# A change to a kernel

A Trainium2 kernel in Tile for eight cores. Each change is traced through the code before it is run; then its result is given, and at the end why.

## The inputs

From the reference program:

~~~python
kernel_name = 'mk_prb_d1_jaxref_r4_38bd3c'
_drawn_inputs = setup_float32
def setup_float32(seed: int=0):
    np.random.seed(seed)
    _w = jnp.asarray
    def _L0_attn_setup():
        import jax, jax.numpy as jnp
        import numpy as np
        K_FACTOR = 0.5
        key = jax.random.key(0)
        k1, k2, k3, k4 = jax.random.split(key, 4)
        B, S, H, I = (1, 512, 1024, 2752)
        x = jax.random.normal(k1, (B, S, H), dtype=jnp.float32)
        w_gate = jax.random.normal(k2, (I, H), dtype=jnp.float32) * 0.02
        w_up = jax.random.normal(k3, (I, H), dtype=jnp.float32) * 0.02
        w_down = jax.random.normal(k4, (H, I), dtype=jnp.float32) * 0.02
        return {'x': x, 'w_gate': w_gate, 'w_up': w_up, 'w_down': w_down}
    _L0_attn_in = _L0_attn_setup()
    def _L0_ffn_setup():
        import jax, jax.numpy as jnp
        import numpy as np
        HID, INT, LAT, NE, K = (1024, 2048, 512, 8, 2)
        LN_EPS = 1e-05
        def _layernorm(x, gamma, beta):
            mu = jnp.mean(x, axis=-1, keepdims=True)
            var = jnp.var(x, axis=-1, keepdims=True)
            return (x - mu) * jax.lax.rsqrt(var + LN_EPS) * gamma + beta
        key = jax.random.key(0)
        ks = jax.random.split(key, 8)
        s = lambda d: 1.0 / np.sqrt(d)
        return {'hidden_states': jax.random.normal(ks[0], (4, 512, HID), jnp.float32), 'gate_w': jax.random.normal(ks[1], (HID, NE), jnp.float32) * s(HID), 'up_w': jax.random.normal(ks[2], (HID, INT), jnp.float32) * s(HID), 'down_w': jax.random.normal(ks[3], (INT, HID), jnp.float32) * s(INT), 'fc1_w': jax.random.normal(ks[4], (HID, LAT), jnp.float32) * s(HID), 'fc2_w': jax.random.normal(ks[5], (LAT, HID), jnp.float32) * s(LAT), 'expert_w': jax.random.normal(ks[6], (LAT, LAT), jnp.float32), 'ln_gamma': jnp.ones((HID,), jnp.float32), 'ln_beta': jnp.zeros((HID,), jnp.float32)}
    _L0_ffn_in = _L0_ffn_setup()
    _d = {'L0_attn_x': _L0_attn_in['x'], 'L0_attn_w_gate': _L0_attn_in['w_gate'], 'L0_attn_w_up': _L0_attn_in['w_up'], 'L0_attn_w_down': _L0_attn_in['w_down'], 'L0_ffn_gate_w': _L0_ffn_in['gate_w'], 'L0_ffn_up_w': _L0_ffn_in['up_w'], 'L0_ffn_down_w': _L0_ffn_in['down_w'], 'L0_ffn_fc1_w': _L0_ffn_in['fc1_w'], 'L0_ffn_fc2_w': _L0_ffn_in['fc2_w'], 'L0_ffn_expert_w': _L0_ffn_in['expert_w'], 'L0_ffn_ln_gamma': _L0_ffn_in['ln_gamma'], 'L0_ffn_ln_beta': _L0_ffn_in['ln_beta']}
    _x0 = _d['L0_attn_x']
    _d['L0_attn_x'] = jax.random.normal(jax.random.fold_in(jax.random.key(0), 1), (4, 512, 1024), dtype=_x0.dtype)
    del _x0
    return _d
def setup_float32(seed=0):
    import zlib
    import numpy as np
    out = dict(_drawn_inputs(seed))
    spreads = {'L0_ffn_ln_gamma': (1.0, 0.2), 'L0_ffn_ln_beta': (0.0, 0.1)}
    factors = {}
    for name, (base, spread) in spreads.items():
        noise = np.random.default_rng([zlib.crc32(name.encode()), seed]).standard_normal(out[name].shape)
        drawn = base * np.exp(spread * noise) if base else spread * noise
        out[name] = jnp.asarray(drawn.astype(out[name].dtype))
    for name, factor in factors.items():
        out[name] = (out[name] * factor).astype(out[name].dtype)
    return out
def setup_inputs():
    return {k: jnp.asarray(v).astype(jnp.bfloat16) for k, v in setup_float32(0).items()}
~~~

## The kernel

This version passes the check below.

~~~python
from concourse import mybir
import concourse.bass as bass
from concourse.libnrt import PhysicalAddress, get_dma_mask_from_physical, logical_to_physical_core_id
AF = mybir.ActivationFunctionType
ALU = mybir.AluOpType
BF = mybir.dt.bfloat16
F32 = mybir.dt.float32
I16 = mybir.dt.int16
KB = 1024
I_DIM = 2752
NCH = 22
KEEP0 = 1376
FIRST, SECOND = 1, 0
PARTS = (
    (FIRST, 0, 512, 0),
    (FIRST, 512, 512, 1),
    (SECOND, 0, 256, 2),
    (SECOND, 256, 256, 3),
    (SECOND, 512, 256, 4),
    (SECOND, 768, 128, 5),
    (SECOND, 896, 64, 5),
    (SECOND, 960, 64, 5),
)
STORES = (
    (FIRST, 0, 512),
    (FIRST, 512, 512),
    (SECOND, 0, 256),
    (SECOND, 256, 256),
    (SECOND, 512, 256),
    (SECOND, 768, 256),
)
NCHUNKS = [(0, 256), (256, 256), (512, 512), (1024, 512), (1536, 512), (2048, 512), (2560, 192)]
GP = [(0, 256), (256, 256), (512, 512), (1024, 512), (1536, 512), (2048, 512), (2560, 192)]
DP = [(0, 8), (8, 15), (15, 22)]
UP = [(0, 256), (256, 512), (768, 512), (1280, 512), (1792, 512), (2304, 448)]
NWARM = 41
GROUPS = [list(range(8))]
def input_shard_spec():
    a8 = ("core_a", "core_b", "hbm")
    return {
        "L0_attn_x": (("core_a", "core_b"), "hbm", None),
        "L0_attn_w_gate": (None, a8),
        "L0_attn_w_up": (None, a8),
        "L0_attn_w_down": (a8, None),
        "L0_ffn_fc1_w": (a8, None),
    }
def kernel(tc, ins, outs):
    nc = tc.nc
    x_d = ins["L0_attn_x"][0, :, :].rearrange("(t p) h -> p t h", p=128)
    with tc.sbuf_pool(name="arena", bufs=1) as ar, tc.sbuf_pool(name="small", bufs=1) as sm, tc.psum_pool(
        name="mm", bufs=8
    ) as pm, tc.manual_schedule():
        gT = ar.tile([128, 8, I_DIM + 8], BF, name="gT", offset=0)
        dT = ar.tile([128, 8, NCH, 128], BF, name="dT", offset=0)
        uT = ar.tile([128, 8, I_DIM], BF, name="uT", offset=44 * KB)
        fin = ar.tile([128, 2, 8, 1024], BF, name="fin", offset=44 * KB)
        y = ar.tile([128, 2, 1024], F32, name="y", offset=76 * KB)
        xb = ar.tile([128, 2, 1024], BF, name="xb", offset=84 * KB)
        upw = ar.tile([128, 8, 2048], BF, name="upw", offset=88 * KB)
        dnw = ar.tile([128, 16, 1024], BF, name="dnw", offset=88 * KB)
        fold = ar.tile([128, 8, 512], BF, name="fold", offset=56 * KB)
        fold_r = ar.tile([128, 512], BF, name="fold_r", offset=64 * KB)
        fc2 = ar.tile([128, 4, 1024], BF, name="fc2", offset=48 * KB)
        sfd = ar.tile([128, 2 * NCH + 5, 128], BF, name="sfd", offset=128 * KB)
        sT = sfd[:, 0 : 2 * NCH, :].rearrange("p (t c) f -> p t c f", t=2)
        f_T = sfd[:, 2 * NCH : 2 * NCH + 4, :]
        S0 = 128 * KB + 256 * (2 * NCH + 5)
        W5 = 5632
        AB = 2 * I_DIM
        s_f = ar.tile([128, NCH * 128 + 640], BF, name="s1", offset=S0 + W5)
        s_t = [ar.tile([128, NCH * 128], BF, name="s0", offset=S0), s_f]
        rl = ar.tile([128, 2, 512], BF, name="rl", offset=S0 + 1 * W5)
        S0 += 1280
        ab = [ar.tile([128, I_DIM], BF, name="ab%d" % t, offset=S0 + 2 * W5 + t * AB) for t in range(2)]
        pT = ar.tile([128, NCH, 256], BF, name="pT", offset=S0 + 2 * W5 + 2 * AB)
        junk = [ar.tile([128, I_DIM], BF, name="junk%d" % t, offset=S0 + 4 * W5 + (2 + t) * AB) for t in range(2)]
        gam = ar.tile([128, 1024], BF, name="gam", offset=124 * KB)
        bet = ar.tile([128, 1024], BF, name="bet", offset=126 * KB)
        g_T = ar.tile([128, I_DIM], BF, name="g_T", offset=S0 + 4 * W5 + 3 * AB)
        u_T = ar.tile([128, I_DIM], BF, name="u_T", offset=S0 + 4 * W5 + 4 * AB)
        d_T = ar.tile([128, NCH, 128], BF, name="d_T", offset=S0 + 4 * W5 + 4 * AB)
        R0 = S0 + 5 * W5 + 4 * AB
        xT = ar.tile([128, 8, 256], BF, name="xT", offset=R0)
        hT = ar.tile([128, 16, 256], BF, name="hT", offset=R0 + 4 * KB)
        exw = ar.tile([128, 4, 512], BF, name="exw", offset=R0 + 12 * KB)
        eo = ar.tile([128, 4, 256], BF, name="eo", offset=R0 + 12 * KB)
        x1 = ar.tile([128, 2, 1024], BF, name="x1", offset=120 * KB)
        xn = ar.tile([128, 2, 1024], BF, name="xn", offset=S0 + 2 * W5 + AB)
        idn = sm.tile([128, 128], BF, name="idn")
        ones = sm.tile([128, 128], BF, name="ones")
        G0 = S0 + 4 * W5 + 2 * AB
        diag = ar.tile([128, 128], BF, name="diag", offset=G0)
        thrB = [ar.tile([128, 128], BF, name="thrB%d" % t, offset=G0 + 256 * (t + 1)) for t in range(2)]
        mhalf = sm.tile([128, 1], F32, name="mhalf")
        st = sm.tile([128, 2, 2, 6], F32, name="st")
        mv = sm.tile([128, 2, 2], F32, name="mv")
        rstd = sm.tile([128, 2], F32, name="rstd")
        lg = sm.tile([128, 2, 8], F32, name="lg")
        t8 = sm.tile([128, 2, 8], F32, name="t8")
        rw = sm.tile([128, 2], F32, name="rw")
        cand = sm.tile([128, 1], F32, name="cand")
        cnt = sm.tile([128, 1], F32, name="cnt")
        okb = sm.tile([128, 1], F32, name="okb")
        eps = sm.tile([128, 1], F32, name="eps")
        nb = sm.tile([128, 1], F32, name="nb")
        asum = sm.tile([128, 1], F32, name="asum")
        q = sm.tile([128, 1], F32, name="q")
        scr = sm.tile([128, 16], BF, name="scr")
        thr = [sm.tile([128, 1], I16, name="thr%d" % t) for t in range(2)]
        def after(first, load):
            tc.add_manual_dep(
                load.ins,
                first.ins.name,
                mybir.DependencyInfo(mybir.DependencyClass.Sync, mybir.DependencyReason.DATA),
                reason="behind the exchange",
            )
        upw_d = ins["L0_ffn_up_w"][:, :].rearrange("(c p) f -> p c f", p=128)
        def upw_load(lo, n):
            return nc.sync.dma_start(out=upw[:, :, lo : lo + n], in_=upw_d[:, :, lo : lo + n])
        for t in range(2):
            for h in range(2):
                nc.sync.dma_start(out=x1[:, t, 512 * h : 512 * h + 512], in_=x_d[:, t, 512 * h : 512 * h + 512])
        upw_load(0, 256)
        upw_load(256, 256)
        upw_load(512, 512)
        nc.sync.dma_start_transpose(out=g_T[:, None, :], in_=ins["L0_attn_w_gate"][:, :])
        upw_load(1024, 256)
        upw_load(1280, 256)
        def mm_tile():
            return pm.tile([128, 512], F32, name="mmp")
        def tr_tile():
            return pm.tile([128, 8, 128], BF, name="mmp")
        nc.gpsimd.memset(ones[:], 1.0)
        nc.gpsimd.memset(idn[:], 0.0)
        nc.gpsimd.affine_select(
            out=idn[:], in_=idn[:], pattern=[[-1, 128]], compare_op=ALU.not_equal, fill=1.0, base=0, channel_multiplier=1
        )
        nc.gpsimd.memset(mhalf[:], -0.5)
        nc.gpsimd.memset(pT[0:64, 21, :], 0.0)
        nc.vector.memset(eps[:], 1e-5)
        nc.vector.memset(cand[:], 16384.0)
        nc.vector.memset(nb[:], 0.5 - 16384.0)
        def bn(src, t, c):
            nc.vector.bn_stats(out=st[:, t, c, :], in_=src[:, t, 512 * c : 512 * c + 512])
        def ln_scale(t, act=False):
            nc.vector.bn_aggr(out=mv[:, t, :], in_=st[:, t, :, :])
            r = rstd[:, t : t + 1]
            if act:
                nc.scalar.activation(out=r, in_=mv[:, t, 1:2], func=AF.Sqrt, bias=eps[:], scale=1.0)
                if t == 0:
                    bn(x1, 1, 0)
                nc.vector.reciprocal(r, r)
            else:
                nc.gpsimd.tensor_scalar(out=r, in0=mv[:, t, 1:2], scalar1=1e-5, scalar2=None, op0=ALU.add)
                nc.gpsimd.tensor_tensor(out=r, in0=r, in1=mhalf[:], op=ALU.pow)
        def ln_norm(dst, src, t, lo=0, hi=1024, op1=ALU.mult):
            nc.vector.tensor_scalar(
                out=dst[:, t, lo:hi],
                in0=src[:, t, lo:hi],
                scalar1=mv[:, t, 0:1],
                scalar2=rstd[:, t : t + 1],
                op0=ALU.subtract,
                op1=op1,
            )
        warm = mm_tile()
        for i in range(NWARM):
            nc.tensor.matmul(warm[:, 0:128], lhsT=ones[:], rhs=ones[:], start=(i == 0), stop=(i == NWARM - 1))
        def x_transpose(t, h):
            tp = tr_tile()
            for c in range(4):
                k = 128 * (4 * h + c)
                nc.tensor.transpose(tp[:, c, :], xn[:, t, k : k + 128], idn[:])
            ev = nc.vector.tensor_copy if h else nc.scalar.copy
            ev(out=xT[:, 4 * h : 4 * h + 4, 128 * t : 128 * t + 128], in_=tp[:, 0:4, :])
        bn(x1, 0, 0)
        bn(x1, 0, 1)
        ln_scale(0, True)
        ln_norm(xn, x1, 0, 0, 512)
        ln_norm(xn, x1, 0, 512, 1024)
        bn(x1, 1, 1)
        for h in range(2):
            x_transpose(0, h)
        ln_scale(1, True)
        ln_norm(xn, x1, 1, 0, 512)
        ln_norm(xn, x1, 1, 512, 1024)
        def gcast(cc, k, dst, src, o, n):
            inc = cc.remote_dma_broadcast_einops(
                dst[:, :, o : o + n], src[:, o : o + n], remote_sem=cc.sems[k], repeat="R p f -> S p R f"
            )
            cc.wait_inc(cc.sems[k], inc, acquire=[dst[:, :, o : o + n]])
        with tc.collective(replica_groups=GROUPS, shared_outs=[gT[:, :, 0:I_DIM]], sems=len(GP)) as cc:
            for i, (o, n) in enumerate(GP):
                gcast(cc, i, gT, g_T, o, n)
        g_in = nc.gpsimd.tensor_copy(out=scr[:, 0:11], in_=gT[:, 0, 0:I_DIM:256])
        def up_mm(ps, j, b, lo, n):
            i = 2 * j + b
            for c in range(8):
                nc.tensor.matmul(
                    ps[:, 256 * b + lo : 256 * b + lo + n],
                    lhsT=upw[:, c, 128 * i : 128 * i + 128],
                    rhs=xT[:, c, lo : lo + n],
                    start=(c == 0),
                    stop=(c == 7),
                )
        def up_out(ps, j):
            a = nc.scalar.activation(out=rl[:, j % 2, :], in_=ps[:], func=AF.Relu)
            nc.vector.tensor_tensor(
                out=hT[:, 2 * j : 2 * j + 2, :].rearrange("p a b -> p (a b)"), in0=ps[:], in1=rl[:, j % 2, :], op=ALU.mult
            )
            return a
        early = [mm_tile() for j in range(2)]
        for lo in range(0, 256, 128):
            for j in range(2):
                for b in range(2):
                    if (lo, j, b) == (0, 1, 1):
                        x_transpose(1, 0)
                        x_transpose(1, 1)
                    up_mm(early[j], j, b, lo, 128)
        for j in range(2):
            up_out(early[j], j)
        for j in range(2, 8):
            ps = mm_tile()
            for b in range(2):
                up_mm(ps, j, b, 0, 256)
            a = up_out(ps, j)
            if j == 2:
                after(a, upw_load(1536, 256))
                upw_load(1792, 256)
                nc.sync.dma_start(
                    out=gT[:, :, I_DIM : I_DIM + 8], in_=ins["L0_ffn_gate_w"][:, :].rearrange("(c p) f -> p c f", p=128)
                )
        def proj(t, w, o, n):
            ps = mm_tile()
            for c in range(8):
                nc.tensor.matmul(
                    ps[:, 0:n],
                    lhsT=xT[:, c, 128 * t : 128 * t + 128],
                    rhs=w[:, c, o : o + n],
                    start=(c == 0),
                    stop=(c == 7),
                )
            return ps
        def gate(t, k):
            o, n = NCHUNKS[k]
            ps = proj(t, gT, o, n if n > 192 else 200)
            if n == 192:
                nc.vector.tensor_copy(out=lg[:, t, :], in_=ps[:, 192:200])
            for lo, m, at in ((0, n, o),) if n > 192 else ((0, 128, o), (64, 128, o + 128)):
                a = nc.scalar.activation(out=s_t[t][:, at : at + m], in_=ps[:, lo : lo + m], func=AF.Silu)
            for at, m, to in ((o, n, o),) if n > 192 else ((o, 128, o), (o + 192, 64, o + 128)):
                nc.vector.tensor_scalar(
                    out=ab[t][:, to : to + m].bitcast(I16),
                    in0=s_t[t][:, at : at + m].bitcast(I16),
                    scalar1=0x7FFF,
                    scalar2=None,
                    op0=ALU.bitwise_and,
                )
            return a
        def d_search(t):
            bit = 16384
            while bit >= 1:
                nc.vector.tensor_scalar(
                    out=junk[0][:].bitcast(I16),
                    in0=ab[t][:].bitcast(I16),
                    scalar1=cand[:],
                    scalar2=None,
                    op0=ALU.is_lt,
                    op1=ALU.add,
                    accum_out=cnt[:],
                )
                nc.vector.tensor_scalar(
                    out=okb[:], in0=cnt[:], scalar1=float(KEEP0), scalar2=float(bit), op0=ALU.is_le, op1=ALU.mult
                )
                last = bit == 1
                nc.vector.scalar_tensor_tensor(
                    out=thr[t][:] if last else cand[:],
                    in0=okb[:],
                    scalar=-1.0 if last else -bit / 2.0,
                    in1=cand[:],
                    op0=ALU.add,
                    op1=ALU.add,
                )
                bit //= 2
                yield
        def a_search(t):
            bit = 16384
            while bit >= 1:
                nc.scalar.activation(
                    out=junk[1][:], in_=ab[t][:].bitcast(I16), func=AF.Sign, bias=nb[:], scale=1.0, accum_out=asum[:]
                )
                nc.scalar.activation(out=q[:], in_=asum[:], func=AF.Sign, bias=1.0, scale=1.0)
                if bit > 1:
                    nc.scalar.activation(out=nb[:], in_=q[:], func=AF.Identity, bias=nb[:], scale=-bit / 2.0)
                bit //= 2
                yield
        ds, as_ = d_search(FIRST), a_search(SECOND)
        def dstep(n=1):
            for _ in range(n):
                next(ds, None)
        def astep(n=1):
            for _ in range(n):
                next(as_, None)
        for k in range(3):
            sent = gate(SECOND, k)
            gate(FIRST, k)
        for k in range(3, 7):
            gate(SECOND, k)
        astep()
        gate(FIRST, 3)
        astep()
        gate(FIRST, 4)
        gate(FIRST, 5)
        gate(FIRST, 6)
        def after_u(load):
            after(u_in, load)
        dnw_d = ins["L0_ffn_down_w"][:, :].rearrange("(c p) f -> p c f", p=128)
        def dnw_load(i):
            return nc.sync.dma_start(out=dnw[:, 4 * i : 4 * i + 4, :], in_=dnw_d[:, 4 * i : 4 * i + 4, :])
        after(sent, dnw_load(0))
        after(g_in, nc.sync.dma_start_transpose(out=u_T[:, None, :], in_=ins["L0_attn_w_up"][:, :]))
        nc.sync.dma_start(out=exw[:], in_=ins["L0_ffn_expert_w"][:, :].rearrange("(c p) f -> p c f", p=128))
        nc.sync.dma_start(out=s_f[:, 2816:3328], in_=ins["L0_ffn_fc1_w"][:, :])
        nc.sync.dma_start(out=s_f[:, 3328:3456], in_=ins["L0_attn_w_down"][:, 2624:2752])
        with tc.collective(replica_groups=GROUPS, shared_outs=[uT[:]], sems=len(UP)) as cc:
            for i, (o, n) in enumerate(UP):
                gcast(cc, i, uT, u_T, o, n)
        u_in = nc.gpsimd.tensor_copy(out=scr[:, 0:6], in_=uT[:, 0, 200:I_DIM:500])
        for jj in range(11):
            ps = mm_tile()
            for b in range(2):
                i = 2 * jj + b
                col = 128 * i if i < 21 else I_DIM - 128
                for c in range(8):
                    nc.tensor.matmul(
                        ps[:, 256 * b : 256 * b + 256],
                        lhsT=uT[:, c, col : col + 128],
                        rhs=xT[:, c, :],
                        start=(c == 0),
                        stop=(c == 7),
                    )
            if jj < 10:
                ev = nc.scalar.copy(out=pT[:, 2 * jj : 2 * jj + 2, :].rearrange("p a b -> p (a b)"), in_=ps[:])
                if jj == 2:
                    after(ev, dnw_load(1))
                    after_u(nc.sync.dma_start_transpose(out=sfd[:, NCH:, :], in_=s_f[:]))
                    after_u(nc.sync.dma_start_transpose(out=d_T[:, 0:21, :], in_=ins["L0_attn_w_down"][:, 0:2688]))
                    after_u(nc.sync.dma_start_transpose(out=sT[:, SECOND, :, :], in_=s_t[SECOND][:]))
                    nc.gpsimd.tensor_copy(out=d_T[:, 21, :], in_=sfd[:, 2 * NCH + 4, :])
                    for i in range(2, 4):
                        dnw_load(i)
            else:
                nc.scalar.copy(out=pT[:, 20, :], in_=ps[:, 0:256])
                u_out = nc.scalar.copy(out=pT[64:128, 21, :], in_=ps[64:128, 256:512])
            if jj % 2:
                astep()
        ps = mm_tile()
        for k in range(4):
            nc.tensor.matmul(ps[:], lhsT=f_T[:, k, :], rhs=exw[:, k, :], start=(k == 0), stop=(k == 3))
        fold_out = nc.scalar.copy(out=fold_r[:], in_=ps[:])
        with tc.collective(replica_groups=GROUPS, shared_outs=[dT[:], fold[:]], sems=len(DP) + 1) as cc:
            inc = cc.remote_dma_broadcast_einops(
                fold[:], fold_r[:], remote_sem=cc.sems[len(DP)], repeat="R p f -> S p R f"
            )
            cc.wait_inc(cc.sems[len(DP)], inc, acquire=[fold[:]])
            def latent(src, w, dst, kk, j):
                ps = mm_tile()
                for b in range(2):
                    m = 2 * j + b
                    for c in range(kk):
                        nc.tensor.matmul(
                            ps[:, 256 * b : 256 * b + 256],
                            lhsT=w[:, c, 128 * m : 128 * m + 128],
                            rhs=src[:, c, :],
                            start=(c == 0),
                            stop=(c == kk - 1),
                        )
                nc.vector.tensor_copy(out=dst[:, 2 * j : 2 * j + 2, :].rearrange("p a b -> p (a b)"), in_=ps[:])
            for load in (
                nc.sync.dma_start(out=fc2[:], in_=ins["L0_ffn_fc2_w"][:, :].rearrange("(c p) f -> p c f", p=128)),
                nc.sync.dma_start(out=gam[:], in_=ins["L0_ffn_ln_gamma"][:].partition_broadcast(128)),
                nc.sync.dma_start(out=bet[:], in_=ins["L0_ffn_ln_beta"][:].partition_broadcast(128)),
            ):
                after(fold_out, load)
            astep()
            dstep(15)
            def on_diag(t):
                nc.vector.tensor_tensor(
                    out=diag[:], in0=idn[:], in1=thr[t][:].bitcast(BF).to_broadcast([128, 128]), op=ALU.mult
                )
            on_diag(FIRST)
            for t in range(2):
                nc.vector.max(out=t8[:, t, :], in_=lg[:, t, :])
                nc.vector.tensor_tensor(out=rw[:, t : t + 1], in0=t8[:, t, 0:1], in1=t8[:, t, 1:2], op=ALU.add)
            def ffn_down(pss, t, c0, c1):
                for c in range(c0, c1):
                    for hh in range(2):
                        m = nc.tensor.matmul(
                            pss[hh][:],
                            lhsT=hT[:, c, 128 * t : 128 * t + 128],
                            rhs=dnw[:, c, 512 * hh : 512 * hh + 512],
                            start=(c == 0),
                            stop=(c == 15),
                        )
                return m
            def shared_out(pss, t):
                ev = nc.scalar.copy if t == FIRST else nc.vector.tensor_copy
                for hh in range(2):
                    ev(out=y[:, t, 512 * hh : 512 * hh + 512], in_=pss[hh][:])
            def routed(t):
                for hh in range(2):
                    ps = mm_tile()
                    for c in range(4):
                        nc.tensor.matmul(
                            ps[:],
                            lhsT=eo[:, c, 128 * t : 128 * t + 128],
                            rhs=fc2[:, c, 512 * hh : 512 * hh + 512],
                            start=(c == 0),
                            stop=(c == 3),
                        )
                    sl = slice(512 * hh, 512 * hh + 512)
                    nc.vector.scalar_tensor_tensor(
                        out=y[:, t, sl], in0=ps[:], scalar=rw[:, t : t + 1], in1=y[:, t, sl], op0=ALU.mult, op1=ALU.add
                    )
            def signed(t):
                nc.vector.tensor_tensor(
                    out=pT[:, :, 128 * t : 128 * t + 128],
                    in0=pT[:, :, 128 * t : 128 * t + 128],
                    in1=sT[:, t, :, :],
                    op=ALU.mult,
                )
                sb = sT[:, t, :, :].bitcast(I16)
                nc.vector.tensor_scalar(out=sb, in0=sb, scalar1=0x7FFF, scalar2=None, op0=ALU.bitwise_and)
            def spread(t):
                ps = mm_tile()
                nc.tensor.matmul(ps[:, 0:128], lhsT=ones[:], rhs=diag[:], start=True, stop=True)
                return ps
            def mask(t, ps):
                nc.vector.tensor_copy(out=thrB[t][:], in_=ps[:, 0:128])
                for lo, hi in ((0, 6), (6, 14), (14, 22)):
                    m = sT[:, t, lo:hi, :]
                    p = pT[:, lo:hi, 128 * t : 128 * t + 128]
                    nc.vector.tensor_tensor(
                        out=m, in0=m, in1=thrB[t][:, None, :].to_broadcast([128, hi - lo, 128]), op=ALU.is_ge
                    )
                    nc.vector.tensor_tensor(out=p, in0=p, in1=m, op=ALU.mult)
            def ln_in(t):
                bn(y, t, 0)
                bn(y, t, 1)
                ln_scale(t)
            def ln_out(t):
                nc.gpsimd.tensor_tensor(out=y[:, t, :], in0=y[:, t, :], in1=gam[:], op=ALU.mult)
                nc.gpsimd.tensor_tensor(out=y[:, t, :], in0=y[:, t, :], in1=xb[:, t, :], op=ALU.add)
            def ln_all(t):
                for a, b, op0, op1 in (
                    (mv[:, t, 0:1], gam[:], ALU.subtract, ALU.mult),
                    (rstd[:, t : t + 1], xb[:, t, :], ALU.mult, ALU.add),
                ):
                    nc.vector.scalar_tensor_tensor(
                        out=y[:, t, :], in0=y[:, t, :], scalar=a, in1=b, op0=op0, op1=op1
                    )
            signed(FIRST)
            def d_piece(i, first):
                lo, hi = DP[i]
                inc = cc.remote_dma_broadcast_einops(
                    dT[:, :, lo:hi, :].rearrange("p r c f -> p r (c f)"),
                    d_T[:, lo:hi, :].rearrange("p c f -> p (c f)"),
                    remote_sem=cc.sems[i],
                    repeat="R p f -> S p R f",
                )
                after(first, cc.last_trigger)
                cc.wait_inc(cc.sems[i], inc, acquire=[dT[:, :, lo:hi, :]])
            astep(3)
            sh = [[mm_tile() for hh in range(2)] for t in range(2)]
            m = ffn_down(sh[FIRST], FIRST, 0, 8)
            d_piece(0, fold_out)
            ffn_down(sh[SECOND], SECOND, 0, 8)
            m = ffn_down(sh[FIRST], FIRST, 8, 16)
            for i in range(1, len(DP)):
                d_piece(i, fold_out)
            for t in range(2):
                nc.gpsimd.tensor_tensor(out=xb[:, t, :], in0=bet[:], in1=x1[:, t, :], op=ALU.add)
            tps = spread(FIRST)
            signed(SECOND)
            mask(FIRST, tps)
            shared_out(sh[FIRST], FIRST)
            ffn_down(sh[SECOND], SECOND, 8, 12)
            latent(xT, fold, eo, 8, 0)
            latent(xT, fold, eo, 8, 1)
            ffn_down(sh[SECOND], SECOND, 12, 16)
            shared_out(sh[SECOND], SECOND)
            astep(15)
        routed(FIRST)
        ln_in(FIRST)
        routed(SECOND)
        ln_norm(y, y, FIRST)
        ln_out(FIRST)
        ln_in(SECOND)
        nc.vector.scalar_tensor_tensor(
            out=thr[SECOND][:], in0=q[:], scalar=0.5, in1=nb[:], op0=ALU.mult, op1=ALU.subtract
        )
        on_diag(SECOND)
        o_d = outs[0].rearrange("a b h -> (a b) h").rearrange("(r t p) h -> p t r h", t=2, p=128)
        def down(parts):
            pss = [mm_tile() for i in parts]
            both = [(c, k) for c in range(12) for k in range(len(parts))]
            rest = [(c, k) for k in range(len(parts)) for c in range(12, NCH)]
            for c, k in both + rest:
                i, ps = parts[k], pss[k]
                if (i, c) == (0, 9):
                    tps = spread(SECOND)
                    mask(SECOND, tps)
                t, lo, n, _ = PARTS[i]
                nc.tensor.matmul(
                    ps[:, 0:n],
                    lhsT=pT[:, c, 128 * t : 128 * t + 128],
                    rhs=dT[:, lo // 128 : -(-(lo + n) // 128), c, lo % 128 : lo % 128 + min(n, 128)],
                    start=(c == 0),
                    stop=(c == NCH - 1),
                )
            for i, ps in zip(parts, pss):
                t, lo, n, _ = PARTS[i]
                sl = slice(lo, lo + n)
                nc.vector.tensor_tensor(out=fin[:, t, 0, sl], in0=ps[:, 0:n], in1=y[:, t, sl], op=ALU.add)
        with tc.collective(replica_groups=GROUPS, shared_outs=[fin[:, :, 1:8, :]], sems=len(STORES)) as cc:
            down((0, 1))
            ln_all(SECOND)
            for i in range(2, len(PARTS)):
                down((i,))
            for arm in tc.SwitchCoreId([mybir.EngineType.Pool, mybir.EngineType.SP], n=512):
                rank = arm.logical % 8
                first = arm.logical - rank
                phys = [logical_to_physical_core_id(first + r, arm.node_id_4, trn_type="TRN2") for r in range(8)]
                masks = [get_dma_mask_from_physical(p, phys[0]) for p in phys]
                if rank == 0:
                    cc.wait_entry_barrier(synchronizes=[fin[:, :, 1:8, :]])
                to = PhysicalAddress.from_phys(phys[0])
                for k, (t, lo, n) in enumerate(STORES):
                    if rank == 0:
                        sl = slice(lo, lo + n)
                        sent = sum(1 for p in PARTS if p[3] == k)
                        cc.wait_inc(
                            cc.sems[k], sent * sum(m.bit_count() for m in masks[1:]), acquire=[fin[:, t, 1:8, sl]]
                        )
                        nc.sync.dma_start(out=o_d[:, t, :, sl], in_=fin[:, t, :, sl])
                for t, lo, n, k in PARTS:
                    if rank != 0:
                        sl = slice(lo, lo + n)
                        cc.remote_dma(
                            fin[:, t, rank, sl],
                            fin[:, t, 0, sl],
                            remote_sem=cc.sems[k],
                            pid=to.pnc,
                            routing_id=to.rid,
                            dma_engine_mask=masks[rank],
                        )
~~~

## The check

Each version is built for the chip and then run in the instruction-level simulator with its race detector on. The run must end, and the outputs must be finite and agree with the reference within bounds. A version can fail by a data race, a semaphore race, a deadlock, NaN or inf, wrong values, a read of memory that it has not written, or a refusal by the build. The simulator fills memory that was never written with NaN and refuses most reads of bytes that still belong to an earlier tile. Tile gives a tile its slot at its first write; tiles of one tag take their slots in the order in which the code first writes them, while other ready work may be reordered; a deadlock over slots is found when the kernel is built.

## Change 1, to the kernel above

~~~diff
--- before.py
+++ after.py
@@ -32,7 +32,7 @@
 NCHUNKS = [(0, 256), (256, 256), (512, 512), (1024, 512), (1536, 512), (2048, 512), (2560, 192)]
 GP = [(0, 256), (256, 256), (512, 512), (1024, 512), (1536, 512), (2048, 512), (2560, 192)]
 DP = [(0, 8), (8, 15), (15, 22)]
-UP = [(0, 256), (256, 512), (768, 512), (1280, 512), (1792, 512), (2304, 448)]
+UP = [(2560, 192), (0, 256), (256, 512), (768, 512), (1280, 512), (1792, 512), (2304, 256)]
 NWARM = 41
 GROUPS = [list(range(8))]
 def input_shard_spec():
@@ -55,22 +55,24 @@
         uT = ar.tile([128, 8, I_DIM], BF, name="uT", offset=44 * KB)
         fin = ar.tile([128, 2, 8, 1024], BF, name="fin", offset=44 * KB)
         y = ar.tile([128, 2, 1024], F32, name="y", offset=76 * KB)
-        xb = ar.tile([128, 2, 1024], BF, name="xb", offset=84 * KB)
         upw = ar.tile([128, 8, 2048], BF, name="upw", offset=88 * KB)
         dnw = ar.tile([128, 16, 1024], BF, name="dnw", offset=88 * KB)
         fold = ar.tile([128, 8, 512], BF, name="fold", offset=56 * KB)
         fold_r = ar.tile([128, 512], BF, name="fold_r", offset=64 * KB)
         fc2 = ar.tile([128, 4, 1024], BF, name="fc2", offset=48 * KB)
-        sfd = ar.tile([128, 2 * NCH + 5, 128], BF, name="sfd", offset=128 * KB)
-        sT = sfd[:, 0 : 2 * NCH, :].rearrange("p (t c) f -> p t c f", t=2)
-        f_T = sfd[:, 2 * NCH : 2 * NCH + 4, :]
-        S0 = 128 * KB + 256 * (2 * NCH + 5)
+        sfd = ar.tile([128, 2 * NCH + 7, 128], BF, name="sfd", offset=128 * KB)
+        SO = (0, NCH + 1)
+        sT = [sfd[:, o : o + NCH, :] for o in SO]
+        f_T = sfd[:, 2 * NCH + 1 : 2 * NCH + 5, :]
+        S0 = 128 * KB + 256 * (2 * NCH + 7)
         W5 = 5632
         AB = 2 * I_DIM
-        s_f = ar.tile([128, NCH * 128 + 640], BF, name="s1", offset=S0 + W5)
-        s_t = [ar.tile([128, NCH * 128], BF, name="s0", offset=S0), s_f]
-        rl = ar.tile([128, 2, 512], BF, name="rl", offset=S0 + 1 * W5)
-        S0 += 1280
+        s_s = ar.tile([128, NCH * 128 + 128], BF, name="s0", offset=S0)
+        s_f = ar.tile([128, NCH * 128 + 768], BF, name="s1", offset=S0 + W5 + 256)
+        s_t = [s_s, s_f]
+        u_x = [s_s[:, 2816:2944], s_f[:, 3456:3584]]
+        rl = ar.tile([128, 2, 512], BF, name="rl", offset=S0 + W5 + 256)
+        S0 += 256 + 1536
         ab = [ar.tile([128, I_DIM], BF, name="ab%d" % t, offset=S0 + 2 * W5 + t * AB) for t in range(2)]
         pT = ar.tile([128, NCH, 256], BF, name="pT", offset=S0 + 2 * W5 + 2 * AB)
         junk = [ar.tile([128, I_DIM], BF, name="junk%d" % t, offset=S0 + 4 * W5 + (2 + t) * AB) for t in range(2)]
@@ -82,8 +84,8 @@
         R0 = S0 + 5 * W5 + 4 * AB
         xT = ar.tile([128, 8, 256], BF, name="xT", offset=R0)
         hT = ar.tile([128, 16, 256], BF, name="hT", offset=R0 + 4 * KB)
-        exw = ar.tile([128, 4, 512], BF, name="exw", offset=R0 + 12 * KB)
-        eo = ar.tile([128, 4, 256], BF, name="eo", offset=R0 + 12 * KB)
+        exw = ar.tile([128, 4, 512], BF, name="exw", offset=116 * KB)
+        eo = ar.tile([128, 4, 256], BF, name="eo", offset=84 * KB)
         x1 = ar.tile([128, 2, 1024], BF, name="x1", offset=120 * KB)
         xn = ar.tile([128, 2, 1024], BF, name="xn", offset=S0 + 2 * W5 + AB)
         idn = sm.tile([128, 128], BF, name="idn")
@@ -321,36 +323,51 @@
         nc.sync.dma_start(out=exw[:], in_=ins["L0_ffn_expert_w"][:, :].rearrange("(c p) f -> p c f", p=128))
         nc.sync.dma_start(out=s_f[:, 2816:3328], in_=ins["L0_ffn_fc1_w"][:, :])
         nc.sync.dma_start(out=s_f[:, 3328:3456], in_=ins["L0_attn_w_down"][:, 2624:2752])
+        for t in range(2):
+            nc.gpsimd.memset(u_x[t][:, 0:64], 0.0)
         with tc.collective(replica_groups=GROUPS, shared_outs=[uT[:]], sems=len(UP)) as cc:
             for i, (o, n) in enumerate(UP):
                 gcast(cc, i, uT, u_T, o, n)
         u_in = nc.gpsimd.tensor_copy(out=scr[:, 0:6], in_=uT[:, 0, 200:I_DIM:500])
-        for jj in range(11):
+        def u_rows(ps, i, at):
+            for c in range(8):
+                nc.tensor.matmul(
+                    ps[:, at : at + 256],
+                    lhsT=uT[:, c, 128 * i : 128 * i + 128],
+                    rhs=xT[:, c, :],
+                    start=(c == 0),
+                    stop=(c == 7),
+                )
+        for jj in range(-1, 10):
             ps = mm_tile()
-            for b in range(2):
-                i = 2 * jj + b
-                col = 128 * i if i < 21 else I_DIM - 128
-                for c in range(8):
-                    nc.tensor.matmul(
-                        ps[:, 256 * b : 256 * b + 256],
-                        lhsT=uT[:, c, col : col + 128],
-                        rhs=xT[:, c, :],
-                        start=(c == 0),
-                        stop=(c == 7),
-                    )
-            if jj < 10:
+            if jj < 0:
+                for t in range(2):
+                    for c in range(8):
+                        nc.tensor.matmul(
+                            ps[:, 256 + 64 * t : 320 + 64 * t],
+                            lhsT=xT[:, c, 128 * t : 128 * t + 128],
+                            rhs=uT[:, c, 2688:2752],
+                            start=(c == 0),
+                            stop=(c == 7),
+                        )
+                u_rows(ps, 20, 0)
+                for t in range(2):
+                    nc.scalar.copy(out=u_x[t][:, 64:128], in_=ps[:, 256 + 64 * t : 320 + 64 * t])
+                nc.scalar.copy(out=pT[:, 20, :], in_=ps[:, 0:256])
+            else:
+                u_rows(ps, 2 * jj, 0)
+                u_rows(ps, 2 * jj + 1, 256)
                 ev = nc.scalar.copy(out=pT[:, 2 * jj : 2 * jj + 2, :].rearrange("p a b -> p (a b)"), in_=ps[:])
                 if jj == 2:
                     after(ev, dnw_load(1))
-                    after_u(nc.sync.dma_start_transpose(out=sfd[:, NCH:, :], in_=s_f[:]))
+                    after_u(nc.sync.dma_start_transpose(out=sfd[:, NCH + 1 :, :], in_=s_f[:]))
                     after_u(nc.sync.dma_start_transpose(out=d_T[:, 0:21, :], in_=ins["L0_attn_w_down"][:, 0:2688]))
-                    after_u(nc.sync.dma_start_transpose(out=sT[:, SECOND, :, :], in_=s_t[SECOND][:]))
-                    nc.gpsimd.tensor_copy(out=d_T[:, 21, :], in_=sfd[:, 2 * NCH + 4, :])
+                    after_u(nc.sync.dma_start_transpose(out=sfd[:, 0 : NCH + 1, :], in_=s_s[:]))
+                    nc.gpsimd.tensor_copy(out=d_T[:, 21, :], in_=sfd[:, 2 * NCH + 5, :])
+                    for t, c in ((FIRST, 2 * NCH + 6), (SECOND, NCH)):
+                        nc.gpsimd.tensor_copy(out=pT[64:128, 21, 128 * t : 128 * t + 128], in_=sfd[64:128, c, :])
                     for i in range(2, 4):
                         dnw_load(i)
-            else:
-                nc.scalar.copy(out=pT[:, 20, :], in_=ps[:, 0:256])
-                u_out = nc.scalar.copy(out=pT[64:128, 21, :], in_=ps[64:128, 256:512])
             if jj % 2:
                 astep()
         ps = mm_tile()
@@ -425,10 +442,10 @@
                 nc.vector.tensor_tensor(
                     out=pT[:, :, 128 * t : 128 * t + 128],
                     in0=pT[:, :, 128 * t : 128 * t + 128],
-                    in1=sT[:, t, :, :],
+                    in1=sT[t],
                     op=ALU.mult,
                 )
-                sb = sT[:, t, :, :].bitcast(I16)
+                sb = sT[t].bitcast(I16)
                 nc.vector.tensor_scalar(out=sb, in0=sb, scalar1=0x7FFF, scalar2=None, op0=ALU.bitwise_and)
             def spread(t):
                 ps = mm_tile()
@@ -437,7 +454,7 @@
             def mask(t, ps):
                 nc.vector.tensor_copy(out=thrB[t][:], in_=ps[:, 0:128])
                 for lo, hi in ((0, 6), (6, 14), (14, 22)):
-                    m = sT[:, t, lo:hi, :]
+                    m = sT[t][:, lo:hi, :]
                     p = pT[:, lo:hi, 128 * t : 128 * t + 128]
                     nc.vector.tensor_tensor(
                         out=m, in0=m, in1=thrB[t][:, None, :].to_broadcast([128, hi - lo, 128]), op=ALU.is_ge
@@ -449,11 +466,11 @@
                 ln_scale(t)
             def ln_out(t):
                 nc.gpsimd.tensor_tensor(out=y[:, t, :], in0=y[:, t, :], in1=gam[:], op=ALU.mult)
-                nc.gpsimd.tensor_tensor(out=y[:, t, :], in0=y[:, t, :], in1=xb[:, t, :], op=ALU.add)
+                nc.gpsimd.tensor_tensor(out=y[:, t, :], in0=y[:, t, :], in1=x1[:, t, :], op=ALU.add)
             def ln_all(t):
                 for a, b, op0, op1 in (
                     (mv[:, t, 0:1], gam[:], ALU.subtract, ALU.mult),
-                    (rstd[:, t : t + 1], xb[:, t, :], ALU.mult, ALU.add),
+                    (rstd[:, t : t + 1], x1[:, t, :], ALU.mult, ALU.add),
                 ):
                     nc.vector.scalar_tensor_tensor(
                         out=y[:, t, :], in0=y[:, t, :], scalar=a, in1=b, op0=op0, op1=op1
@@ -478,7 +495,7 @@
             for i in range(1, len(DP)):
                 d_piece(i, fold_out)
             for t in range(2):
-                nc.gpsimd.tensor_tensor(out=xb[:, t, :], in0=bet[:], in1=x1[:, t, :], op=ALU.add)
+                nc.gpsimd.tensor_tensor(out=x1[:, t, :], in0=bet[:], in1=x1[:, t, :], op=ALU.add)
             tps = spread(FIRST)
             signed(SECOND)
             mask(FIRST, tps)
~~~

### Trace

1. Hunks in order.
 - `UP`: seven pieces, and `sems=len(UP)` becomes 7.
 - Arena: `xb` goes; `sfd` has 51 blocks with `sT` at blocks 0 and 23; `s_s` is 2944 wide and `s_f` 3584 wide; `u_x` views are new; S0 moves.
 - `exw` moves to 116 KB and `eo` to 84 KB.
 - u phase: memsets of `u_x`, `u_rows`, a loop over -1..9, two wider transposes, and two copies into `pT[64:128, 21]`.
 - `signed` and `mask` index `sT[t]`.
 - `ln_out`, `ln_all` and the bet add use `x1` in place of `xb`.

2. Do the pieces cover uT? 192+256+4*512+256 = 2752, contiguous from 0 to 2752 with 2560 first. Each piece has its own semaphore k. The g pieces have the same form. The cover is exact.

3. Arena bytes. `sfd` runs 131072..144128 (51*256). `s_s` takes 5888, to 150016. `s_f` starts at S0+5632+256 = 150016 and takes 7168, to 157184. S0 becomes 145920, so ab0 starts at 145920+11264 = 157184 and ab1 ends at 168192. `pT` is 168192..179456. junk0 starts at 179456, and g_T/junk1 at 184960..190464. u_T/d_T start at 190464, and d_T ends at 196096 = R0. xT ends at 200192 and hT at 208384. The old arena ended at 195072+16384 = 211456, so the total shrinks by 3072 while the small pool stays the same. Space does not refuse it.

4. Transpose block counts. `s_f` is 28 blocks into `sfd[:, 23:51]`, also 28. fc1 columns 2816..3327 are blocks 22..25, landing at 45..48, which is `f_T`. Down columns 3328..3455 are block 26, landing at 49 = `2 * NCH + 5`. u_x FIRST is block 27, landing at 50 = `2 * NCH + 6`. `s_s` is 23 blocks into 0..22, with u_x SECOND at block 22 = `NCH`. Every index agrees.

5. Is the u tail in the right partitions? At jj=-1 the matmul takes lhsT = xT (128 tokens) and rhs = 64 columns 2688..2751, giving [token, row]. It lands in `u_x[t][:, 64:128]`. After transposition those rows sit on partitions 64..127, where `pT[64:128, 21]` wants them. Columns 0..63 come from `nc.gpsimd.memset(u_x[t][:, 0:64], 0.0)`, so the transpose source is fully written. The GpSimd copies read SBUF only, which is allowed.

6. PSUM at jj=-1: three groups share one bank, at columns 256..319, 320..383 and 0..255. Each runs to stop before the next start. The Trainium skill's PSUM page says a start clears bits, not data, and no earlier group adds afterwards. Reads of columns 0..383 see written values. Trips jj=0 and jj=9 write blocks 0,1 and 18,19; block 20 comes from jj=-1. All 21 blocks plus the tail are covered.

7. `x1` in place of `xb`: the add has out and in1 on identical elements, and `x1`'s other readers are the early bn and ln_norm. `ln_out` and `ln_all` come later in code. `eo` at 86016..88064 lies in uT's last 4 KB, past `y` (77824..86016). It is first written by `latent`, after the u loop. `fin` ends at 77824. These lifetimes are sequential.

8. `exw` at 116 KB: 4*512*2 = 4096 bytes, so 118784..122880. `x1` starts at 122880, which is clear. `upw` and `dnw` both cover 90112..122880. Dnw chunk c sits at 90112+2048c, so exw covers exactly dnw chunks 14 and 15. Question: are the lifetimes apart?
 Code order of the writers and readers:
 - `after(sent, dnw_load(0))` is dnw's first write.
 - `nc.sync.dma_start(out=exw[:], ...)` is exw's first write.
 - At jj==2, `for i in range(2, 4): dnw_load(i)`; i=3 writes chunks 12..15, bytes 114688..122880.
 - After the loop, `rhs=exw[:, k, :]` reads exw for the fold.
 - Much later `ffn_down` reads dnw, chunks 14 and 15 included, last for SECOND.
 The lifetimes interleave: dnw is alive from before exw's first write until after exw's last read. The old place, R0+12 KB, touched neither.

9. What does that do? A tile takes its place at its first write, and a release depends on all its accessors. dnw takes 88..120 KB at load 0. exw's first write then needs bytes dnw still holds, and dnw's release needs the `ffn_down` matmuls. These stand behind the fold matmul under `tc.manual_schedule()`, in TensorE program order. The fold matmul needs exw. The cycle is: exw load, dnw release, ffn_down, fold matmul, exw load.

10. Could another reading save it? If overlap at fixed offsets were followed only by bytes in code order, load 3 would overwrite exw before the fold reads it. Only if load 3 itself waited for the later fold read would the data survive. No printed `after` does that; load 3 carries no manual dependency. In the passing code the overlapping pairs checked (upw/dnw, uT/fold, gT/dT, junk0/diag, u_T/d_T) are sequential as whole tiles, so they do not show that interleaving is accepted. How fixed offsets are tracked is not printed.

11. Remaining places: `signed` and `mask` on `sT[t]` keep shape [128, 22, 128]; slices `lo:hi` match `pT`. The copy into block 21 precedes `signed(FIRST)` in code. No second fault appears.

12. Weighing: the one fault is exw laid inside the live dnw tile. By first-write placement it closes a slot cycle, met at build before any value is computed. The clobber ranks second. The forecast is a deadlock found when the kernel is built.

Verdict before the run: it deadlocks (chance of passing: 12 in 100).

### Result

The version deadlocked.

~~~text
concourse.bass_interp.DeadlockException: Deadlock detected!
Tile exw_131 (needed by I-630, InstDMACopy from kernel.py::323) is waiting for a slot of tag 'offset=118784 bytes=4096 bufs=1 align_bytes=32' of pool 'arena' (bufs=1); live tiles on the bytes of that tag's free slots: dnw_111.
If tiles on the same bytes must be live at the same time, give one of them other bytes, for example with offset= or a larger ring window.
Core 0, ins I-631, InstDMACopy from kernel.py::324 deadlocked waiting for instruction I-630, InstDMACopy from kernel.py::323 to start in instruction I-631
Core 0, ins I-632, InstDMACopy from kernel.py::325 deadlocked waiting for instruction I-631, InstDMACopy from kernel.py::324 to start in instruction I-632
Core 0, ins I-740, InstDMACopy from kernel.py::320 deadlocked waiting for instruction I-632, InstDMACopy from kernel.py::325 to start in instruction I-740
Core 0, ins I-741, InstDmaTransposeAnt from kernel.py::363 deadlocked waiting for instruction I-632, InstDMACopy from kernel.py::325 to complete in instruction I-741
Core 0, ins I-741, InstDmaTransposeAnt from kernel.py::363 deadlocked waiting for instruction I-631, InstDMACopy from kernel.py::324 to complete in instruction I-741
Core 0, ins I-741, InstDmaTransposeAnt from kernel.py::363 deadlocked waiting for instruction I-740, InstDMACopy from kernel.py::320 to start in instruction I-741
Core 0, ins I-742, InstDmaTransposeAnt from kernel.py::364 deadlocked waiting for instruction I-741, InstDmaTransposeAnt from kernel.py::363 to start in instruction I-742
Core 0, ins I-743, InstDmaTransposeAnt from kernel.py::365 deadlocked waiting for instruction I-742, InstDmaTransposeAnt from kernel.py::364 to start in instruction I-743
Core 0, ins I-744, InstTensorCopy from kernel.py::366 deadlocked waiting for instruction I-741, InstDmaTransposeAnt from kernel.py::363 to complete in instruction I-744
Core 0, ins I-745, InstTensorCopy from kernel.py::368 deadlocked waiting for in
~~~

## Trying a fix

Steps 8 and 9 found it: exw_131, the DMA I-630, waits for 4096 bytes at 118784 that dnw_111 holds. The repair uses junk0's bytes, idle until `dstep(15)`. Separately, `u_in` samples no column of piece (2304, 256), weakening `after_u`; stride 256 mends that.

~~~diff
--- before.py
+++ after.py
@@ -85,5 +85,5 @@
         xT = ar.tile([128, 8, 256], BF, name="xT", offset=R0)
         hT = ar.tile([128, 16, 256], BF, name="hT", offset=R0 + 4 * KB)
-        exw = ar.tile([128, 4, 512], BF, name="exw", offset=116 * KB)
+        exw = ar.tile([128, 4, 512], BF, name="exw", offset=S0 + 4 * W5 + 2 * AB)
         eo = ar.tile([128, 4, 256], BF, name="eo", offset=84 * KB)
         x1 = ar.tile([128, 2, 1024], BF, name="x1", offset=120 * KB)
@@ -329,5 +329,5 @@
             for i, (o, n) in enumerate(UP):
                 gcast(cc, i, uT, u_T, o, n)
-        u_in = nc.gpsimd.tensor_copy(out=scr[:, 0:6], in_=uT[:, 0, 200:I_DIM:500])
+        u_in = nc.gpsimd.tensor_copy(out=scr[:, 0:11], in_=uT[:, 0, 0:I_DIM:256])
         def u_rows(ps, i, at):
             for c in range(8):
~~~

exw now covers 179456..183552, between pT's end and g_T, inside junk0. Nothing is written there before exw, and junk0's first write follows the fold matmul in code, so no cycle remains and the arena's end stays at 208384. The eleven samples fit scr and touch all seven pieces. The risk is a second fault in the new tail path, whose block numbers and partitions agree with the code; passing is likely. Chance of passing: 85 in 100.

The patched version passed the check.

The run confirms that the message is gone and that the new tail path passes; it was not run on a chip. The patch cures the fault for the check. Now `junk0`'s first search write waits for the fold matmul, which gives up any earlier start. The `u_in` edit was not tested alone, so its need is not proven. By the code, offset 0, between the last gate and `dT`, would also hold `exw`; that place was not run.

## Why change 1 failed

By the message, a tile waits for its place while another live tile holds any of its bytes. The whole tile counts, so `dnw`'s first load claims chunks 14 and 15 too, long before `dnw_load(3)` fills them. Before the change `exw` shared its place, R0 + 12 KB, only with `eo`, first written after the fold matmul, so the two lifetimes never interleaved.

On a chip. The build stops while the instructions are being ordered, so no program exists and nothing reaches a chip.

The trace in hindsight. The forecast was right: step 8 found the interleaved lifetimes, and step 9 drew the slot cycle. Step 9 left out a second way the cycle closes: I-740, a later `dnw` load, queues behind the stuck `exw` load. Step 10 left open how fixed offsets are tracked. Tile keeps the first writes of overlapping tiles in program order, each waiting for the last use of the earlier ones on its bytes, so load 3 overwriting `exw` was not a possible outcome. Step 2 checked that the pieces cover `uT` but not that `u_in` still samples each one. The last sentence of step 11 passes over the same gap: in change 1 `after_u` no longer puts the transposes behind the arrival of piece (2304, 256). The recounts of step 3 hold, and the patched version keeps what steps 4 to 7 checked, in which the run shows no fault.

To carry over. When a tile is placed by `offset=` on bytes of another tile, compare whole-tile lifetimes, from the first write to the last use, not the lifetimes of the shared bytes. If they interleave, check whether any use of the earlier tile needs the waiting write, or stands in a queue behind it or behind what reads it.
